# Re-timed softmax-sum, normalisation and projection schedule in the transformer block, with related tile-pool changes

A Trainium2 kernel in Tile, reviewed for correctness before it was run.

## The reference

~~~python
import numpy as np
import jax
import jax.numpy as jnp
def _softmax(x, axis=-1):
    return jax.nn.softmax(x, axis=axis)
def _gelu(x):
    return jax.nn.gelu(x, approximate=True)
def _silu(x):
    return jax.nn.silu(x)
def _sigmoid(x):
    return jax.nn.sigmoid(x)
def _layernorm(x, axis=-1, eps=1e-05):
    m = jnp.mean(x, axis=axis, keepdims=True)
    v = jnp.var(x, axis=axis, keepdims=True)
    return (x - m) / jnp.sqrt(v + eps)
def _scatter_add(tgt, idx, src, axis=0):
    return tgt.at[idx].add(src)
def _segment_sum(src, seg, n):
    return jax.ops.segment_sum(src, seg, n)
kernel_name = 'mk_cond_resid_d1_seqx_r2_696c7f'
def setup_inputs(seed: int=0):
    np.random.seed(seed)
    _w = jnp.asarray
    def _rec_inputs():
        import jax
        import jax.numpy as jnp
        _rk = jax.random.key(seed)
        x = 7.22e-05 + 1 * jax.random.normal(jax.random.fold_in(_rk, 1), (4, 1024, 512), jnp.float32)
        _lenS = 1024 - jax.random.randint(jax.random.fold_in(_rk, 7), (4,), 0, max(1, 1024 // 4) + 1, jnp.int32)
        _lenS2 = 1024 - jax.random.randint(jax.random.fold_in(_rk, 8), (4,), 0, max(1, 1024 // 4) + 1, jnp.int32)
        cond_256 = 0.000887014 + 1.03683 * jax.random.normal(jax.random.fold_in(_rk, 11), (4, 128), jnp.float32)
        return (x, cond_256)
    x, cond_256 = _rec_inputs()
    def _L0_cond_setup():
        import jax, jax.numpy as jnp
        import numpy as np
        D_MODEL = 512
        D_T = 128
        N_HEADS = 16
        HIDDEN = 4 * D_MODEL
        EPS = 1e-06
        def _tc_rmsnorm(x, t, gw, gb, bw, bb):
            g = (t @ gw.T + gb)[:, None, :]
            b = (t @ bw.T + bb)[:, None, :]
            inv_rms = jax.lax.rsqrt(jnp.mean(x * x, axis=-1, keepdims=True) + EPS)
            return g * x * inv_rms + b
        def _attention(x, Wq, Wk, Wv, Wo):
            B, L, D = x.shape
            H = N_HEADS
            dh = D // H
            scale = np.sqrt(dh).astype(np.float32)
            q = (x @ Wq.T).reshape(B, L, H, dh)
            k = (x @ Wk.T).reshape(B, L, H, dh)
            v = (x @ Wv.T).reshape(B, L, H, dh)
            attn = jnp.einsum('blhd,bmhd->bhlm', q, k) / scale
            p = jax.nn.softmax(attn, axis=-1)
            o = jnp.einsum('bhlm,bmhd->blhd', p, v).reshape(B, L, D)
            return o @ Wo.T
        def _swiglu(x, gate_w, hid_w, out_w):
            return jax.nn.silu(x @ gate_w.T) * (x @ hid_w.T) @ out_w.T
        key = jax.random.key(seed)
        ks = jax.random.split(key, 20)
        B, L = (8, 512)
        s_d = 1.0 / np.sqrt(D_MODEL)
        s_t = 1.0 / np.sqrt(D_T)
        s_h = 1.0 / np.sqrt(HIDDEN)
        return {'x': jax.random.normal(ks[0], (B, L, D_MODEL), jnp.float32), 't': jax.random.normal(ks[1], (B, D_T), jnp.float32), 'Wq': jax.random.normal(ks[2], (D_MODEL, D_MODEL), jnp.float32) * s_d, 'Wk': jax.random.normal(ks[3], (D_MODEL, D_MODEL), jnp.float32) * s_d, 'Wv': jax.random.normal(ks[4], (D_MODEL, D_MODEL), jnp.float32) * s_d, 'Wo': jax.random.normal(ks[5], (D_MODEL, D_MODEL), jnp.float32) * s_d, 'g1w': jax.random.normal(ks[6], (D_MODEL, D_T), jnp.float32) * s_t, 'g1b': jnp.ones((D_MODEL,), jnp.float32), 'b1w': jax.random.normal(ks[7], (D_MODEL, D_T), jnp.float32) * s_t, 'b1b': jnp.zeros((D_MODEL,), jnp.float32), 'g2w': jax.random.normal(ks[8], (D_MODEL, D_T), jnp.float32) * s_t, 'g2b': jnp.ones((D_MODEL,), jnp.float32), 'b2w': jax.random.normal(ks[9], (D_MODEL, D_T), jnp.float32) * s_t, 'b2b': jnp.zeros((D_MODEL,), jnp.float32), 'gate_w': jax.random.normal(ks[10], (HIDDEN, D_MODEL), jnp.float32) * s_d, 'hid_w': jax.random.normal(ks[11], (HIDDEN, D_MODEL), jnp.float32) * s_d, 'out_w': jax.random.normal(ks[12], (D_MODEL, HIDDEN), jnp.float32) * s_h}
    _L0_cond_all = _L0_cond_setup()
    _L0_cond_in = {k: v for k, v in _L0_cond_all.items() if k in ('Wq', 'Wk', 'Wv', 'Wo', 'g1w', 'g1b', 'b1w', 'b1b', 'g2w', 'g2b', 'b2w', 'b2b', 'gate_w', 'hid_w', 'out_w')}
    del _L0_cond_all
    return {'x': x, 'cond_256': cond_256, 'L0_cond_Wq': _L0_cond_in['Wq'], 'L0_cond_Wk': _L0_cond_in['Wk'], 'L0_cond_Wv': _L0_cond_in['Wv'], 'L0_cond_Wo': _L0_cond_in['Wo'], 'L0_cond_g1w': _L0_cond_in['g1w'], 'L0_cond_g1b': _L0_cond_in['g1b'], 'L0_cond_b1w': _L0_cond_in['b1w'], 'L0_cond_b1b': _L0_cond_in['b1b'], 'L0_cond_g2w': _L0_cond_in['g2w'], 'L0_cond_g2b': _L0_cond_in['g2b'], 'L0_cond_b2w': _L0_cond_in['b2w'], 'L0_cond_b2b': _L0_cond_in['b2b'], 'L0_cond_gate_w': _L0_cond_in['gate_w'], 'L0_cond_hid_w': _L0_cond_in['hid_w'], 'L0_cond_out_w': _L0_cond_in['out_w']}
def reference(x, cond_256, L0_cond_Wq, L0_cond_Wk, L0_cond_Wv, L0_cond_Wo, L0_cond_g1w, L0_cond_g1b, L0_cond_b1w, L0_cond_b1b, L0_cond_g2w, L0_cond_g2b, L0_cond_b2w, L0_cond_b2b, L0_cond_gate_w, L0_cond_hid_w, L0_cond_out_w):
    import jax
    import jax.numpy as jnp
    def _L0_cond_ref(x, t, Wq, Wk, Wv, Wo, g1w, g1b, b1w, b1b, g2w, g2b, b2w, b2b, gate_w, hid_w, out_w):
        import jax, jax.numpy as jnp
        import numpy as np
        D_MODEL = 512
        D_T = 128
        N_HEADS = 16
        HIDDEN = 4 * D_MODEL
        EPS = 1e-06
        def _tc_rmsnorm(x, t, gw, gb, bw, bb):
            g = (t @ gw.T + gb)[:, None, :]
            b = (t @ bw.T + bb)[:, None, :]
            inv_rms = jax.lax.rsqrt(jnp.mean(x * x, axis=-1, keepdims=True) + EPS)
            return g * x * inv_rms + b
        def _attention(x, Wq, Wk, Wv, Wo):
            B, L, D = x.shape
            H = N_HEADS
            dh = D // H
            scale = np.sqrt(dh).astype(np.float32)
            q = (x @ Wq.T).reshape(B, L, H, dh)
            k = (x @ Wk.T).reshape(B, L, H, dh)
            v = (x @ Wv.T).reshape(B, L, H, dh)
            attn = jnp.einsum('blhd,bmhd->bhlm', q, k) / scale
            p = jax.nn.softmax(attn, axis=-1)
            o = jnp.einsum('bhlm,bmhd->blhd', p, v).reshape(B, L, D)
            return o @ Wo.T
        def _swiglu(x, gate_w, hid_w, out_w):
            return jax.nn.silu(x @ gate_w.T) * (x @ hid_w.T) @ out_w.T
        x = x + _attention(_tc_rmsnorm(x, t, g1w, g1b, b1w, b1b), Wq, Wk, Wv, Wo)
        return x + _swiglu(_tc_rmsnorm(x, t, g2w, g2b, b2w, b2b), gate_w, hid_w, out_w)
    x = x + _L0_cond_ref(x, cond_256, L0_cond_Wq, L0_cond_Wk, L0_cond_Wv, L0_cond_Wo, L0_cond_g1w, L0_cond_g1b, L0_cond_b1w, L0_cond_b1b, L0_cond_g2w, L0_cond_g2b, L0_cond_b2w, L0_cond_b2b, L0_cond_gate_w, L0_cond_hid_w, L0_cond_out_w)
    return x
_drawn_inputs = setup_inputs
def setup_inputs(seed=0):
    import zlib
    import numpy as np
    out = dict(_drawn_inputs(seed))
    spreads = {'L0_cond_g1b': (1.0, 0.2),
     'L0_cond_b1b': (0.0, 0.1),
     'L0_cond_g2b': (1.0, 0.2),
     'L0_cond_b2b': (0.0, 0.1)}
    factors = {}
    for name, (base, spread) in spreads.items():
        noise = np.random.default_rng([zlib.crc32(name.encode()), seed]).standard_normal(out[name].shape)
        drawn = base * np.exp(spread * noise) if base else spread * noise
        out[name] = jnp.asarray(drawn.astype(out[name].dtype))
    for name, factor in factors.items():
        out[name] = (out[name] * factor).astype(out[name].dtype)
    return out
~~~

## The kernel before

This version passed the check below.

~~~python
import math
from collections import deque
from contextlib import ExitStack
import concourse.bass as bass
import concourse.tile as tile
from concourse import mybir
from concourse.masks import make_identity
from concourse._compat import with_exitstack
F32 = mybir.dt.float32
BF16 = mybir.dt.bfloat16
AF = mybir.ActivationFunctionType
ALU = mybir.AluOpType
AX = mybir.AxisListType
PSUM = bass.MemoryType.PSUM
P = 128
NB = 512
EPS = 1e-6
N_HEADS = 16
@with_exitstack
def tile_cond_transformer_block(
    ctx: ExitStack,
    tc: tile.TileContext,
    x: bass.AP,
    cond_t: bass.AP,
    mod_w: bass.AP,
    mod_b: bass.AP,
    kq_w: bass.AP,
    vo_w: bass.AP,
    gh_w: bass.AP,
    out_w: bass.AP,
    out: bass.AP,
):
    nc = tc.nc
    NBLK, _, C, _ = x.shape
    B = cond_t.shape[1]
    D = C * P
    NF = gh_w.shape[0]
    QB = NBLK // B
    L = QB * NB
    KT = L // P
    DH = D // N_HEADS
    HG = P // DH
    FG = 4
    HQ = 256
    QT = HQ // P
    UN = KT // 2
    RAW = 9
    PACE = 1.6
    FIRST = 1.75
    SCALE = 1.0 / math.sqrt(DH)
    const = ctx.enter_context(tc.tile_pool(name="const", bufs=1))
    sb = ctx.enter_context(tc.tile_pool(name="sb", bufs=1))
    ps_sc = ctx.enter_context(tc.tile_pool(name="ps_sc", bufs=1, space=PSUM))
    ps_av = ctx.enter_context(tc.tile_pool(name="ps_av", bufs=1, space=PSUM))
    ps = ctx.enter_context(tc.tile_pool(name="ps", bufs=3, space=PSUM))
    ident = const.tile([P, P], F32, tag="ident", name="ident")
    make_identity(nc, ident)
    ident_bf = const.tile([P, P], BF16, tag="ident_bf", name="ident_bf")
    make_identity(nc, ident_bf)
    ones_mean = const.tile([P, P], F32, tag="ones_mean", name="ones_mean")
    nc.vector.memset(ones_mean, 1.0 / D)
    ones_sum = const.tile([P, DH], F32, tag="ones_sum", name="ones_sum")
    nc.vector.memset(ones_sum, 1.0)
    eps = const.tile([P, 1], F32, tag="eps", name="eps")
    nc.vector.memset(eps, EPS)
    NP = 3 * HG
    split = [const.tile([P, QT, P], BF16, tag=f"split{i}", name=f"split{i}") for i in range(2)]
    for t in split:
        nc.vector.memset(t, 0.0)
    pick = const.tile([NP, HG], F32, tag="pick", name="pick")
    nc.vector.tensor_reduce(pick, ident[:NP, :NP].rearrange("p (h i) -> p h i", i=3), AX.X, ALU.add)
    select = const.tile([NP, HG, P], BF16, tag="select", name="select")
    nc.vector.tensor_copy(select, pick.unsqueeze(2).to_broadcast([NP, HG, P]))
    mod = const.tile([P, 4 * C, B], F32, tag="mod", name="mod")
    condT = const.tile([P, B], F32, tag="condT", name="condT")
    modb = const.tile([P, 4 * C], F32, tag="modb", name="modb")
    modw = sb.tile([P, 4 * D], F32, tag="b", name="modw", bufs=2)
    nc.scalar.dma_start(out=condT, in_=cond_t)
    nc.scalar.dma_start(out=modb, in_=mod_b)
    kq_s = {(b, hg): tc.dram_tile([P, 2, L], F32, name=f"kqs{b}_{hg}") for b in range(B) for hg in range(C)}
    v_s = [tc.dram_tile([P, C, KT, P], F32, name=f"vs{b}") for b in range(B)]
    inv_s = {}
    columns = [P]
    def mm(dst, w, moving, start: bool, stop: bool):
        n = columns[0]
        for k in range(0, P, n):
            nc.tensor.matmul(dst[k : k + n, :], w[:, k : k + n], moving, start=start, stop=stop)
    y, wkq, wv, wo, kq, v = {}, {}, {}, {}, {}, {}
    raw, rmax, shift, mT, av, acc, avs, oT = {}, {}, {}, {}, {}, {}, {}, {}
    x2, res, h, fw, ow = {}, {}, {}, {}, {}
    state = {}
    def norm_squares(dst, tag: str, k: int):
        sq = [sb.tile([P, NB], F32, tag="t", name=f"sq{tag}_{2 * k + i}", bufs=3) for i in range(2)]
        for i in range(2):
            nc.scalar.activation(sq[i], dst[:, 2 * k + i, :], AF.Square)
        if k == 0:
            state[tag] = sb.tile([P, NB], F32, tag="tot", name=f"tot{tag}", bufs=1)
            nc.vector.tensor_tensor(state[tag], sq[0], sq[1], ALU.add)
        else:
            for t in sq:
                nc.vector.tensor_tensor(state[tag], state[tag], t, ALU.add)
    def norm_root(tag: str):
        pm = ps.tile([P, NB], F32, tag="w", name=f"pm{tag}")
        mm(pm, ones_mean, state.pop(tag), True, True)
        inv = sb.tile([P, NB], F32, tag="inv", name=f"inv{tag}", bufs=1)
        nc.scalar.activation(inv, pm, AF.Sqrt, bias=eps)
        state[tag] = inv
    def compact(tag: str, t, rows: int, n: int):
        inv_s[tag] = tc.dram_tile([P // rows, n], F32, name=f"sums{tag}")
        nc.scalar.dma_start(out=inv_s[tag], in_=t[0:P:rows, :])
    def take(tag: str):
        src = inv_s.pop(tag)
        few = sb.tile([P, src.shape[0] * src.shape[1] // P], F32, tag="few", name=f"few{tag}", bufs=2)
        nc.scalar.dma_start(out=few, in_=src.rearrange("h (p c) -> (h p) c", c=few.shape[1]))
        state["few", tag] = few
    def invert(tag: str):
        few = state["few", tag]
        nc.vector.reciprocal(few, few)
    def put(tag: str):
        few = state.pop(("few", tag))
        inv_s[tag] = tc.dram_tile(list(few.shape), F32, name=f"invs{tag}")
        nc.scalar.dma_start(out=inv_s[tag], in_=few)
    def spread_inverse(tag: str, t, rows: int, n: int):
        src = inv_s.pop(tag).rearrange("(h p) c -> h (p c)", p=rows)
        for h in range(P // rows):
            nc.scalar.dma_start(
                out=t[h * rows : (h + 1) * rows, :], in_=src[h : h + 1, :].to_broadcast([rows, n])
            )
    def norm_compact(tag: str):
        compact(tag, state[tag], P, NB)
    def norm_spread(tag: str):
        spread_inverse(tag, state[tag], P, NB)
    def norm_scale(dst, tag: str, c: int):
        nc.vector.tensor_tensor(dst[:, c, :], dst[:, c, :], state[tag], ALU.mult)
    def norm_mod(which: int, b: int, dst, c: int):
        nc.scalar.activation(
            dst[:, c, :],
            dst[:, c, :],
            AF.Identity,
            bias=mod[:, (2 * which + 1) * C + c, b : b + 1],
            scale=mod[:, 2 * which * C + c, b : b + 1],
        )
    def norm_sum(dst, tag: str):
        pm = ps.tile([P, NB], F32, tag="w", name=f"pm{tag}")
        for c in range(C):
            sq = sb.tile([P, NB], F32, tag="t", name=f"sq{tag}_{c}", bufs=3)
            nc.scalar.activation(sq, dst[:, c, :], AF.Square)
            nc.tensor.matmul(pm, ones_mean, sq, start=(c == 0), stop=(c == C - 1))
        inv = sb.tile([P, NB], F32, tag="inv" if tag == "a0_0" else "tot", name=f"inv{tag}", bufs=1)
        nc.scalar.activation(inv, pm, AF.Sqrt, bias=eps)
        nc.vector.reciprocal(inv, inv)
        state[tag] = inv
    def norm_rest(which: int, b: int, dst, tag: str):
        for c in range(C):
            norm_scale(dst, tag, c)
            norm_mod(which, b, dst, c)
    def load_modw(which: int):
        cols = slice(which * 2 * D, (which + 1) * 2 * D)
        nc.sync.dma_start(out=modw[:, cols], in_=mod_w[:, cols])
    def load_y(b: int, half: int):
        t = sb.tile([P, C, NB], F32, tag="a", name=f"y{b}_{half}", bufs=3)
        for c in range(0, C, 1 if b == 0 else C):
            to = slice(c, c + 1 if b == 0 else C)
            nc.sync.dma_start(out=t[:, to, :], in_=x[b * QB + half][:, to, :])
        y[b, half] = t
    def load_wkq(hg: int):
        t = sb.tile([P, 2, C, P], F32, tag="fw", name=f"wkq{hg}", bufs=3)
        nc.sync.dma_start(out=t, in_=kq_w[hg])
        wkq[hg] = t
    def project_kq(b: int, hg: int, which: int, half: int):
        pp = ps.tile([P, NB], F32, tag="w", name=f"pkq{b}_{hg}_{which}_{half}")
        for c in range(C):
            mm(pp, wkq[hg][:, which, c, :], y[b, half][:, c, :], c == 0, c == C - 1)
        def evict():
            if (b, hg) == (0, 0) and (which, half) != (1, 1):
                at = which * L + half * NB
                t = kq[0][:, at : at + NB]
            else:
                t = sb.tile([P, NB], F32, tag="st", name=f"st{b}_{hg}_{which}_{half}", bufs=2)
            nc.scalar.activation(t, pp, AF.Copy, scale=SCALE if which else 1.0)
            nc.sync.dma_start(out=kq_s[b, hg][:, which, half * NB : (half + 1) * NB], in_=t)
        return evict
    def project_v(b: int, kt: int):
        half, col = divmod(kt * P, NB)
        pp = ps.tile([P, NB], F32, tag="w", name=f"pv{b}_{kt}")
        for c in range(C):
            mm(pp, y[b, half][:, c, col : col + P], wv[0][:, c, :], c == 0, c == C - 1)
        def evict():
            t = sb.tile([P, NB], F32, tag="st", name=f"sv{b}_{kt}", bufs=2)
            nc.scalar.copy(t, pp)
            nc.sync.dma_start(out=v_s[b][:, :, kt, :], in_=t.rearrange("p (a c) -> p a c", a=C))
        return evict
    def load_kq(m: int):
        n, hg = divmod(m, C)
        b, qb = divmod(n, QB)
        t = sb.tile([P, L + NB], F32, tag="kq", name=f"kq{m}", bufs=2)
        nc.sync.dma_start(out=t[:, :L], in_=kq_s[b, hg][:, 0, :])
        nc.sync.dma_start(out=t[:, L:], in_=kq_s[b, hg][:, 1, qb * NB : (qb + 1) * NB])
        kq[m] = t
    def load_v(m: int):
        n, hg = divmod(m, C)
        t = sb.tile([P, KT, P], F32, tag="v", name=f"v{m}", bufs=2)
        nc.sync.dma_start(out=t, in_=v_s[n // QB][:, hg, :, :])
        v[m] = t
    def scores(r: int):
        j, u = divmod(r, UN)
        m, qh = divmod(j, NB // HQ)
        t = kq[m]
        sc = ps_sc.tile([P, HG, 2, HQ], F32, tag="sc", name=f"sc{r}")
        q0 = L + qh * HQ
        for k in range(2):
            kt = 2 * u + k
            for i in range(HG):
                rows = slice(i * DH, (i + 1) * DH)
                nc.tensor.matmul(
                    sc[:, i, k, :], t[rows, kt * P : (kt + 1) * P], t[rows, q0 : q0 + HQ], start=True, stop=True
                )
        raw[r] = sb.tile([P, HG, 2, HQ], F32, tag="raw", name=f"raw{r}", bufs=RAW)
        state["sc", r] = sc
    def keep(r: int):
        nc.scalar.copy(raw[r], state.pop(("sc", r)))
    def running_max(r: int):
        j, u = divmod(r, UN)
        if u == 0:
            return
        if u == 1:
            rmax[j] = sb.tile([P, HG, 2, HQ], F32, tag="rmax", name=f"rmax{j}")
            nc.vector.tensor_tensor(rmax[j], raw[r - 1], raw[r], ALU.max)
        else:
            nc.vector.tensor_tensor(rmax[j], rmax[j], raw[r], ALU.max)
    def fold_max(j: int):
        t = rmax[j]
        nc.vector.tensor_tensor(t[:, :, 0, :], t[:, :, 0, :], t[:, :, 1, :], ALU.max)
    def max_T(j: int):
        pt = ps_sc.tile([P, HQ // P, HG, P], F32, tag="sc", name=f"mt{j}")
        for qt in range(HQ // P):
            for i in range(HG):
                nc.tensor.transpose(pt[:, qt, i, :], rmax[j][:, i, 0, qt * P : (qt + 1) * P], ident)
        state["mt", j] = pt
    def parts(j: int):
        top = sb.tile([P, HQ // P, HG], F32, tag="top", name=f"top{j}")
        nc.vector.tensor_reduce(top, state.pop(("mt", j)), AX.X, ALU.max)
        to = split[j % 2][:, :, :NP].rearrange("p a (h i) -> p a h i", i=3)
        nc.vector.tensor_scalar_mul(to[:, :, :, 0], top, -1.0)
        nc.vector.tensor_tensor(top, top, to[:, :, :, 0], ALU.add)
        nc.vector.tensor_scalar_mul(to[:, :, :, 1], top, -1.0)
        nc.vector.scalar_tensor_tensor(to[:, :, :, 2], top, -1.0, to[:, :, :, 1], ALU.mult, ALU.subtract)
    def parts_T(j: int):
        pt = ps.tile([P, HQ // P, P], BF16, tag="w", name=f"pt{j}")
        for qt in range(HQ // P):
            nc.tensor.transpose(pt[:, qt, :], split[j % 2][:, qt, :], ident_bf)
        mT[j] = sb.tile([NP, HQ], BF16, tag="mT", name=f"mT{j}", bufs=2)
        nc.scalar.copy(mT[j], pt[:NP, :, :].rearrange("p a b -> p (a b)"))
    def spread(j: int):
        shift[j] = sb.tile([P, HG, HQ], F32, tag="shift", name=f"shift{j}")
        t = mT.pop(j)
        for k in range(0, HG, 2):
            pp = ps.tile([P, 2, HQ], F32, tag="w", name=f"sp{j}_{k}")
            for i in range(2):
                nc.tensor.matmul(pp[:, i, :], select[:, k + i, :], t, start=True, stop=True)
            nc.scalar.copy(shift[j][:, k : k + 2, :], pp)
    def shifted(r: int):
        t = raw[r]
        nc.vector.tensor_tensor(
            t, t, shift[r // UN].unsqueeze(2).to_broadcast([P, HG, 2, HQ]), ALU.add
        )
    def exponential(r: int):
        nc.scalar.activation(raw[r], raw[r], AF.Exp)
    def weighted(r: int):
        j, u = divmod(r, UN)
        m = j // (NB // HQ)
        if u == 0:
            av[j] = ps_av.tile([P, HQ], F32, tag="av", name=f"av{j}")
        for k in range(2):
            kt = 2 * u + k
            for i in range(HG):
                nc.tensor.matmul(
                    av[j][i * DH : (i + 1) * DH, :],
                    v[m][:, kt, i * DH : (i + 1) * DH],
                    raw[r][:, i, k, :],
                    start=(kt == 0),
                    stop=(kt == KT - 1),
                )
    def accumulate(r: int):
        j, u = divmod(r, UN)
        if u == 0:
            acc[j] = raw[r]
        else:
            nc.gpsimd.dma_start(
                out=acc[j].rearrange("p h k q -> p (h k q)"),
                in_=raw[r].rearrange("p h k q -> p (h k q)"),
                accum_op=ALU.add,
            )
    def fold_sum(j: int):
        t = acc[j]
        nc.gpsimd.dma_start(out=t[:, :, 0, :], in_=t[:, :, 1, :], accum_op=ALU.add)
    def take_av(j: int):
        avs[j] = sb.tile([P, HQ], F32, tag="avs", name=f"avs{j}", bufs=2)
        nc.scalar.copy(avs[j], av.pop(j))
    def sums(j: int):
        total = ps.tile([P, HQ], F32, tag="w", name=f"sum{j}")
        a = acc.pop(j)
        for i in range(HG):
            nc.tensor.matmul(total[i * DH : (i + 1) * DH, :], ones_sum, a[:, i, 0, :], start=True, stop=True)
        state["sum", j] = total
    def sums_out(j: int):
        t = sb.tile([P, HQ], F32, tag="rec", name=f"total{j}", bufs=2)
        nc.scalar.copy(t, state.pop(("sum", j)))
        compact(f"s{j}", t, DH, HQ)
    def sums_in(j: int):
        t = sb.tile([P, HQ], F32, tag="rec", name=f"rec{j}", bufs=2)
        spread_inverse(f"s{j}", t, DH, HQ)
        state["rec", j] = t
    def inverse(j: int):
        rec = sb.tile([P, HQ], F32, tag="rec", name=f"rec{j}", bufs=2)
        nc.vector.reciprocal(rec, state.pop(("sum", j)))
        state["rec", j] = rec
    def normalize(j: int):
        m, qh = divmod(j, NB // HQ)
        n, hg = divmod(m, C)
        rec = state.pop(("rec", j))
        if qh == 0:
            oT[n, hg] = sb.tile([P, NB], F32, tag=f"oT{hg}", name=f"oT{m}")
        nc.vector.tensor_tensor(oT[n, hg][:, qh * HQ : (qh + 1) * HQ], avs.pop(j), rec, ALU.mult)
    def load_res(n: int):
        res[n] = sb.tile([P, C, NB], F32, tag="b", name=f"res{n}", bufs=2)
        nc.sync.dma_start(out=res[n], in_=x[n])
    def load_wo(n: int):
        t = sb.tile([P, C, D], F32, tag="a", name=f"wo{n}", bufs=3)
        nc.sync.dma_start(out=t, in_=vo_w[1])
        for d in range(C):
            wo[d] = t[:, :, d * P : (d + 1) * P]
    def project_out(n: int, d: int):
        if d == 0:
            x2[n] = sb.tile([P, C, NB], F32, tag="a", name=f"x2_{n}", bufs=3)
        if n == 0 and d % 2 == 0:
            t = sb.tile([P, C, 2 * P], F32, tag="fw", name=f"wo{n}_{d}", bufs=3)
            nc.sync.dma_start(out=t, in_=vo_w[1][:, :, d * P : (d + 2) * P])
            for i in range(2):
                wo[d + i] = t[:, :, i * P : (i + 1) * P]
        pp = ps.tile([P, NB], F32, tag="w", name=f"po{n}_{d}")
        for c in range(C):
            mm(pp, wo[d][:, c, :], oT[n, c], c == 0, c == C - 1)
        def evict():
            nc.vector.tensor_tensor(x2[n][:, d, :], pp, res[n][:, d, :], ALU.add)
            if n == NBLK - 1:
                nc.vector.tensor_tensor(res[n][:, d, :], res[n][:, d, :], x2[n][:, d, :], ALU.add)
        return evict
    def add_res(n: int):
        nc.gpsimd.dma_start(
            out=res[n].rearrange("p c q -> p (c q)"),
            in_=x2[n].rearrange("p c q -> p (c q)"),
            accum_op=ALU.add,
        )
    def load_f(n: int, f: int):
        t = sb.tile([P, 2, C, P], F32, tag="fw", name=f"fw{n}_{f}", bufs=3)
        nc.sync.dma_start(out=t, in_=gh_w[f])
        fw[n, f] = t
        t = sb.tile([P, D], F32, tag="ow", name=f"ow{n}_{f}", bufs=FG + 1)
        nc.sync.dma_start(out=t, in_=out_w[f])
        ow[n, f] = t
    def hidden(n: int, f: int, a: int):
        pp = ps.tile([P, NB], F32, tag="w", name=f"ph{n}_{f}_{a}")
        for c in range(C):
            mm(pp, fw[n, f][:, a, c, :], x2[n][:, c, :], c == 0, c == C - 1)
        def evict():
            if a == 0:
                t = sb.tile([P, NB], F32, tag="t", name=f"t{n}_{f}", bufs=3)
                nc.scalar.activation(t, pp, AF.Tanh, scale=0.5)
                h[n, f] = sb.tile([P, NB], F32, tag="h", name=f"h{n}_{f}", bufs=FG + 1)
                nc.vector.scalar_tensor_tensor(h[n, f], t, 1.0, pp, ALU.add, ALU.mult)
            else:
                nc.vector.tensor_tensor(h[n, f], pp, h[n, f], ALU.mult)
        return evict
    def contract(n: int, g: int, d: int):
        pp = ps.tile([P, NB], F32, tag="w", name=f"pc{n}_{g}_{d}")
        for k in range(FG):
            f = g * FG + k
            mm(pp, ow[n, f][:, d * P : (d + 1) * P], h[n, f], k == 0, k == FG - 1)
        def evict():
            r = res[n][:, d, :]
            nc.vector.scalar_tensor_tensor(r, pp, 0.5, r, ALU.mult, ALU.add)
            if g == NF // FG - 1:
                nc.sync.dma_start(out=out[n][:, d, :], in_=r)
        return evict
    NR = NBLK * C * (NB // HQ) * UN
    BS = C * (NB // HQ) * UN
    MS = BS // C
    pinned = {}
    first = deque()
    queue = deque()
    halfway = {}
    ended = {}
    def pin(g, fn, *a):
        pinned.setdefault(g, []).append((fn, a))
    def between(g, fn, *a):
        halfway.setdefault(g, []).append((fn, a))
    def after(g, fn, *a):
        ended.setdefault(g, []).append((fn, a))
    def chains_of(b: int, half: int):
        todo = []
        for hg in range(C):
            todo.append(((load_wkq, (hg,)), project_kq, (b, hg, 0, half)))
            todo.append((None, project_kq, (b, hg, 1, half)))
        for kt in range(half * KT // 2, (half + 1) * KT // 2):
            todo.append((None, project_v, (b, kt)))
        return todo
    def enqueue(g: int, load, fn, a):
        queue.append((g, load, fn, a))
    for kt in range(KT // 2, KT):
        enqueue(0, None, project_v, (0, kt))
    for hg in range(1, C):
        enqueue(0, (load_wkq, (hg,)), project_kq, (0, hg, 0, 0))
        enqueue(0, None, project_kq, (0, hg, 0, 1))
        enqueue(0, None, project_kq, (0, hg, 1, 0))
    for hg in range(C):
        enqueue(0, (load_wkq, (hg,)), project_kq, (0, hg, 1, 1))
    for b in range(1, B):
        for half in range(QB):
            s = math.ceil((len(queue) + 1) / FIRST)
            if s > BS + 11:
                s += 2
            tag = f"a{b}_{half}"
            pin(max(s - 11, 0), load_y, b, half)
            for k in range(2):
                after(s - 9 + k, lambda b=b, half=half, tag=tag, k=k: norm_squares(y[b, half], tag, k))
            between(s - 7, norm_root, tag)
            between(s - 7, norm_compact, tag)
            after(s - 7, take, tag)
            between(s - 6, invert, tag)
            after(s - 6, put, tag)
            between(s - 5, norm_spread, tag)
            for c in range(C):
                between(s - 4, lambda b=b, half=half, tag=tag, c=c: norm_scale(y[b, half], tag, c))
                after(s - 4 + c // 2, lambda b=b, half=half, c=c: norm_mod(0, b, y[b, half], c))
            for load, fn, a in chains_of(b, half):
                enqueue(s, load, fn, a)
    for n in range(NBLK):
        g0 = (n + 1) * BS
        pin(g0 - 2, load_res, n)
        if n:
            pin(g0 + 3, load_wo, n)
        for d in range(C):
            first.append((g0 + (10 if n < NBLK - 1 else 8), None, project_out, (n, d)))
        if n < NBLK - 1:
            tag = f"f{n}"
            after(g0 + 12, add_res, n)
            for k in range(2):
                after(g0 + 12 + k, lambda n=n, tag=tag, k=k: norm_squares(x2[n], tag, k))
            between(g0 + 14, norm_root, tag)
            between(g0 + 14, norm_compact, tag)
            after(g0 + 14, take, tag)
            between(g0 + 15, invert, tag)
            after(g0 + 15, put, tag)
            between(g0 + 16, norm_spread, tag)
            for c in range(C):
                after(g0 + 17 + c // 2, lambda n=n, tag=tag, c=c: norm_scale(x2[n], tag, c))
            for c in range(C):
                after(g0 + 18 + c // 2, lambda n=n, c=c: norm_mod(1, n // QB, x2[n], c))
            g1 = g0 + 20
        else:
            g1 = 1 << 20
        for g in range(NF // FG):
            for k in range(FG):
                for a in range(2):
                    load = None if a else (load_f, (n, g * FG + k))
                    enqueue(g1, load, hidden, (n, g * FG + k, a))
            for d in range(C):
                enqueue(g1, None, contract, (n, g, d))
    for m in range(1, NBLK * C):
        pin(m * MS - 2, load_kq, m)
    for m in range(NBLK * C):
        pin(m * MS + 4, load_v, m)
    loads = deque(load for _, load, _, _ in queue if load is not None)
    def fetch():
        if loads:
            load, a = loads.popleft()
            load(*a)
    def chain(g: int):
        q = first if first and first[0][0] <= g else queue
        if not q or q[0][0] > g:
            return None
        _, load, fn, a = q.popleft()
        if load is not None:
            fetch()
        return fn(*a)
    with tc.manual_schedule(
        engines={mybir.EngineType.PE, mybir.EngineType.DVE, mybir.EngineType.Activation, mybir.EngineType.Pool}
    ):
        load_y(0, 0)
        load_modw(0)
        load_wkq(0)
        load_y(0, 1)
        wv[0] = sb.tile([P, C, D], F32, tag="b", name="wv", bufs=2)
        nc.sync.dma_start(out=wv[0], in_=vo_w[0])
        load_modw(1)
        fetch()
        norm_sum(y[0, 0], "a0_0")
        def modulation(k: int):
            pm = ps.tile([P, 4 * C, B], F32, tag="w", name=f"pmod{k}")
            cols = slice(k * 2 * C, (k + 1) * 2 * C)
            for i in range(k * 2 * C, (k + 1) * 2 * C):
                nc.tensor.matmul(pm[:, i, :], modw[:, i * P : (i + 1) * P], condT, start=True, stop=True)
            nc.vector.tensor_tensor(
                mod[:, cols, :], pm[:, cols, :], modb[:, cols].unsqueeze(2).to_broadcast([P, 2 * C, B]), ALU.add
            )
        modulation(0)
        norm_rest(0, 0, y[0, 0], "a0_0")
        kq[0] = sb.tile([P, L + NB], F32, tag="kq", name="kq0", bufs=2)
        evicts = [project_kq(0, 0, which, 0) for which in range(2)]
        norm_sum(y[0, 1], "a0_1")
        for evict in evicts:
            evict()
        norm_rest(0, 0, y[0, 1], "a0_1")
        for kt in range(KT // 2):
            project_v(0, kt)()
            if kt == 0:
                modulation(1)
        project_kq(0, 0, 0, 1)()
        direct = NR // UN - 1
        late = None
        credit = 0.0
        g = 0
        while g < NR + 10 or pinned or ended:
            kind = g % UN
            r_x, r_v = g - UN - 1, g - UN - 2
            x_on, v_on = 0 <= r_x < NR, 0 <= r_v < NR
            j_m = g // UN - 1
            m_on = 0 <= j_m < NR // UN
            j_s = g // UN - 2
            s_on = 0 <= j_s < NR // UN
            j_n = g // UN - 3
            n_on = 0 <= j_n < NR // UN
            columns[0] = DH
            if g < NR:
                scores(g)
            if x_on and kind in (2, 3):
                shifted(r_x)
            if late is not None:
                late()
                late = None
            if kind == 0:
                if n_on and j_n >= direct:
                    inverse(j_n)
                if x_on:
                    shifted(r_x)
                if n_on:
                    if j_n >= direct:
                        normalize(j_n)
            if kind == 2 and n_on and j_n < direct:
                normalize(j_n)
            if kind == 0 and n_on and j_n < direct:
                take(f"s{j_n}")
            for fn, a in pinned.pop(g, []):
                fn(*a)
            if kind == 1 and m_on:
                spread(j_m)
            if g < NR:
                keep(g)
            if kind == 1 and x_on:
                shifted(r_x)
            if x_on:
                exponential(r_x)
            if v_on:
                weighted(r_v)
                accumulate(r_v)
            if kind == 2 and s_on:
                fold_sum(j_s)
            if kind == 1 and n_on and j_n < direct:
                sums_in(j_n)
            if kind == 1 and s_on:
                take_av(j_s)
            credit = min(credit + (FIRST if g < BS + 20 else PACE), 2.9)
            due = bool(first) and first[0][0] <= g
            evict = None
            if credit >= 1 or due or kind == 0:
                evict = chain(g)
                credit -= evict is not None
            if kind == 3 and s_on:
                sums(j_s)
                if j_s < direct:
                    sums_out(j_s)
            if g < NR:
                running_max(g)
            if evict is not None:
                evict()
            if kind == 3 and g < NR:
                fold_max(g // UN)
            for fn, a in halfway.pop(g, []):
                fn(*a)
            if kind == 0 and m_on:
                columns[0] = P
                max_T(j_m)
                parts(j_m)
            if credit >= 1 or due or kind == 0:
                late = chain(g)
                credit -= late is not None
            if kind == 0 and m_on:
                parts_T(j_m)
            if kind == 0 and n_on and j_n < direct:
                invert(f"s{j_n}")
                put(f"s{j_n}")
            columns[0] = DH
            for fn, a in ended.pop(g, []):
                fn(*a)
            g += 1
        columns[0] = P
        if late is not None:
            late()
        n = NBLK - 1
        held = sum(a[0] < n for _, _, _, a in queue)
        squares = []
        for c, tag in enumerate(("st", "st", "tot", "inv")):
            sq = sb.tile([P, NB], F32, tag=tag, name=f"sqf{n}_{c}", bufs=2 if tag == "st" else 1)
            nc.scalar.activation(sq, x2[n][:, c, :], AF.Square)
            squares.append(sq)
        for _ in range(2):
            chain(1 << 30)()
        pm = ps.tile([P, NB], F32, tag="w", name=f"pmf{n}")
        for c in range(C):
            nc.tensor.matmul(pm, ones_mean, squares[c], start=(c == 0), stop=(c == C - 1))
        inv = sb.tile([P, NB], F32, tag="tot", name=f"invf{n}", bufs=1)
        nc.scalar.activation(inv, pm, AF.Sqrt, bias=eps)
        nc.vector.reciprocal(inv, inv)
        state[f"f{n}"] = inv
        for _ in range(2, held):
            chain(1 << 30)()
        norm_rest(1, n // QB, x2[n], f"f{n}")
        while first or queue:
            chain(1 << 30)()
def kernel(**inputs):
    import numpy as np
    import concourse.bacc as bacc
    from concourse.bass_utils import run_bass_kernel_spmd
    given = {k.removeprefix("L0_cond_"): np.asarray(a) for k, a in inputs.items()}
    x = given["x"]
    B, L, D = x.shape
    C = D // P
    NF = given["gate_w"].shape[0] // P
    NBLK = B * L // NB
    norms = ("g1", "b1", "g2", "b2")
    def inputs_first(w):
        return w.reshape(-1, P, C, P).transpose(0, 3, 2, 1)
    arrays = {
        "x": x.reshape(NBLK, NB, C, P).transpose(0, 3, 2, 1),
        "cond_t": given["cond_256"].T,
        "mod_w": np.concatenate([given[f"{n}w"].T for n in norms], axis=1),
        "mod_b": np.concatenate([given[f"{n}b"].reshape(C, P) for n in norms], axis=0).T,
        "kq_w": np.stack([inputs_first(given["Wk"]), inputs_first(given["Wq"])], axis=2),
        "vo_w": np.stack([given[w].reshape(D, C, P).transpose(2, 1, 0) for w in ("Wv", "Wo")]),
        "gh_w": np.stack([inputs_first(given["gate_w"]), inputs_first(given["hid_w"])], axis=2),
        "out_w": given["out_w"].reshape(D, NF, P).transpose(1, 2, 0),
    }
    arrays = {f"in_{k}": np.ascontiguousarray(a) for k, a in arrays.items()}
    nc = bacc.Bacc("TRN2", target_bir_lowering=False, num_devices=1)
    args = [
        nc.dram_tensor(k, a.shape, mybir.dt.from_np(a.dtype), kind="ExternalInput").ap() for k, a in arrays.items()
    ]
    args.append(nc.dram_tensor("out", arrays["in_x"].shape, F32, kind="ExternalOutput").ap())
    with tile.TileContext(nc) as tc:
        tile_cond_transformer_block(tc, *args)
    got = run_bass_kernel_spmd(nc, [arrays], core_ids=[0]).results[0]["out"]
    return got.transpose(0, 3, 2, 1).reshape(B, L, D)
~~~

## The change

The change gives each step of the softmax-denominator round trip (compact, take, invert, put, spread) its own schedule slot, so the in-order Activation queue waits less on DMAs. `normalize` therefore runs one chunk later, and the output projection, the second norm and the feed-forward start are moved back to match. The first norm of later batches takes its reciprocal directly on the full tile instead of going through DRAM. One pace, `PACE`, now drives all background chains; `avs` gets a third buffer and `modb` borrows the `shift` slot to pay for it.

~~~diff
--- before.py
+++ after.py
@@ -45,9 +45,8 @@
     QT = HQ // P
     UN = KT // 2
     RAW = 9
     PACE = 1.6
-    FIRST = 1.75
     SCALE = 1.0 / math.sqrt(DH)
     const = ctx.enter_context(tc.tile_pool(name="const", bufs=1))
     sb = ctx.enter_context(tc.tile_pool(name="sb", bufs=1))
     ps_sc = ctx.enter_context(tc.tile_pool(name="ps_sc", bufs=1, space=PSUM))
@@ -72,9 +71,9 @@
     select = const.tile([NP, HG, P], BF16, tag="select", name="select")
     nc.vector.tensor_copy(select, pick.unsqueeze(2).to_broadcast([NP, HG, P]))
     mod = const.tile([P, 4 * C, B], F32, tag="mod", name="mod")
     condT = const.tile([P, B], F32, tag="condT", name="condT")
-    modb = const.tile([P, 4 * C], F32, tag="modb", name="modb")
+    modb = sb.tile([P, 4 * C], F32, tag="shift", name="modb")
     modw = sb.tile([P, 4 * D], F32, tag="b", name="modw", bufs=2)
     nc.scalar.dma_start(out=condT, in_=cond_t)
     nc.scalar.dma_start(out=modb, in_=mod_b)
     kq_s = {(b, hg): tc.dram_tile([P, 2, L], F32, name=f"kqs{b}_{hg}") for b in range(B) for hg in range(C)}
@@ -294,9 +293,9 @@
     def fold_sum(j: int):
         t = acc[j]
         nc.gpsimd.dma_start(out=t[:, :, 0, :], in_=t[:, :, 1, :], accum_op=ALU.add)
     def take_av(j: int):
-        avs[j] = sb.tile([P, HQ], F32, tag="avs", name=f"avs{j}", bufs=2)
+        avs[j] = sb.tile([P, HQ], F32, tag="avs", name=f"avs{j}", bufs=3)
         nc.scalar.copy(avs[j], av.pop(j))
     def sums(j: int):
         total = ps.tile([P, HQ], F32, tag="w", name=f"sum{j}")
         a = acc.pop(j)
@@ -416,21 +415,17 @@
     for hg in range(C):
         enqueue(0, (load_wkq, (hg,)), project_kq, (0, hg, 1, 1))
     for b in range(1, B):
         for half in range(QB):
-            s = math.ceil((len(queue) + 1) / FIRST)
-            if s > BS + 11:
+            s = math.ceil((len(queue) + 1) / PACE)
+            if s > BS + 14:
                 s += 2
             tag = f"a{b}_{half}"
-            pin(max(s - 11, 0), load_y, b, half)
+            pin(max(s - 10, 0), load_y, b, half)
             for k in range(2):
-                after(s - 9 + k, lambda b=b, half=half, tag=tag, k=k: norm_squares(y[b, half], tag, k))
-            between(s - 7, norm_root, tag)
-            between(s - 7, norm_compact, tag)
-            after(s - 7, take, tag)
-            between(s - 6, invert, tag)
-            after(s - 6, put, tag)
-            between(s - 5, norm_spread, tag)
+                after(s - 8 + k, lambda b=b, half=half, tag=tag, k=k: norm_squares(y[b, half], tag, k))
+            between(s - 6, norm_root, tag)
+            after(s - 5, lambda tag=tag: nc.vector.reciprocal(state[tag], state[tag]))
             for c in range(C):
                 between(s - 4, lambda b=b, half=half, tag=tag, c=c: norm_scale(y[b, half], tag, c))
                 after(s - 4 + c // 2, lambda b=b, half=half, c=c: norm_mod(0, b, y[b, half], c))
             for load, fn, a in chains_of(b, half):
@@ -440,25 +435,25 @@
         pin(g0 - 2, load_res, n)
         if n:
             pin(g0 + 3, load_wo, n)
         for d in range(C):
-            first.append((g0 + (10 if n < NBLK - 1 else 8), None, project_out, (n, d)))
+            first.append((g0 + (14 if n < NBLK - 1 else 8), None, project_out, (n, d)))
         if n < NBLK - 1:
             tag = f"f{n}"
-            after(g0 + 12, add_res, n)
+            after(g0 + 17, add_res, n)
             for k in range(2):
-                after(g0 + 12 + k, lambda n=n, tag=tag, k=k: norm_squares(x2[n], tag, k))
-            between(g0 + 14, norm_root, tag)
-            between(g0 + 14, norm_compact, tag)
-            after(g0 + 14, take, tag)
-            between(g0 + 15, invert, tag)
-            after(g0 + 15, put, tag)
-            between(g0 + 16, norm_spread, tag)
+                after(g0 + 16 + k, lambda n=n, tag=tag, k=k: norm_squares(x2[n], tag, k))
+            between(g0 + 18, norm_root, tag)
+            between(g0 + 18, norm_compact, tag)
+            after(g0 + 19, take, tag)
+            between(g0 + 21, invert, tag)
+            after(g0 + 21, put, tag)
+            between(g0 + 23, norm_spread, tag)
             for c in range(C):
-                after(g0 + 17 + c // 2, lambda n=n, tag=tag, c=c: norm_scale(x2[n], tag, c))
+                after(g0 + 24 + c // 2, lambda n=n, tag=tag, c=c: norm_scale(x2[n], tag, c))
             for c in range(C):
-                after(g0 + 18 + c // 2, lambda n=n, c=c: norm_mod(1, n // QB, x2[n], c))
-            g1 = g0 + 20
+                after(g0 + 25 + c // 2, lambda n=n, c=c: norm_mod(1, n // QB, x2[n], c))
+            g1 = g0 + 27
         else:
             g1 = 1 << 20
         for g in range(NF // FG):
             for k in range(FG):
@@ -516,9 +511,9 @@
             project_v(0, kt)()
             if kt == 0:
                 modulation(1)
         project_kq(0, 0, 0, 1)()
-        direct = NR // UN - 1
+        direct = NR // UN - 2
         late = None
         credit = 0.0
         g = 0
         while g < NR + 10 or pinned or ended:
@@ -546,12 +541,16 @@
                     shifted(r_x)
                 if n_on:
                     if j_n >= direct:
                         normalize(j_n)
-            if kind == 2 and n_on and j_n < direct:
-                normalize(j_n)
-            if kind == 0 and n_on and j_n < direct:
+            j_o = g // UN - 4
+            o_on = 0 <= j_o < direct
+            if kind == 2 and o_on:
+                normalize(j_o)
+            if kind == 1 and n_on and j_n < direct:
                 take(f"s{j_n}")
+            if kind == 3 and n_on and j_n < direct:
+                put(f"s{j_n}")
             for fn, a in pinned.pop(g, []):
                 fn(*a)
             if kind == 1 and m_on:
                 spread(j_m)
@@ -565,13 +564,13 @@
                 weighted(r_v)
                 accumulate(r_v)
             if kind == 2 and s_on:
                 fold_sum(j_s)
-            if kind == 1 and n_on and j_n < direct:
-                sums_in(j_n)
+            if kind == 0 and o_on:
+                sums_in(j_o)
             if kind == 1 and s_on:
                 take_av(j_s)
-            credit = min(credit + (FIRST if g < BS + 20 else PACE), 2.9)
+            credit = min(credit + (PACE), 2.9)
             due = bool(first) and first[0][0] <= g
             evict = None
             if credit >= 1 or due or kind == 0:
                 evict = chain(g)
@@ -596,11 +595,10 @@
                 late = chain(g)
                 credit -= late is not None
             if kind == 0 and m_on:
                 parts_T(j_m)
-            if kind == 0 and n_on and j_n < direct:
+            if kind == 2 and n_on and j_n < direct:
                 invert(f"s{j_n}")
-                put(f"s{j_n}")
             columns[0] = DH
             for fn, a in ended.pop(g, []):
                 fn(*a)
             g += 1
~~~

## The check

The check is the build for the chip, then a run in the instruction-level simulator with its race detector on. The run must end, and the outputs must be finite and agree with the reference within bounds. The ways it can end:

A. it passes
B. a data race: two accesses to the same memory (SBUF, PSUM or DRAM) that nothing orders, a PSUM bank conflict among them
C. a semaphore race: a wait that different increments can meet, or an increment or clear that is not ordered with a wait and can change what the wait sees
D. deadlock or hang: instructions wait on each other for ever, whether the build finds the cycle, the simulator stops, or the run times out
E. NaN or inf turns up in an output or on the way
F. wrong values: finite, but they differ from the reference by more than the check allows
G. a read of memory that was never written or still holds another tile's data, or an access out of bounds
H. the build refuses the kernel: no space, an operand or instruction that the hardware rules do not allow, or a check of the builder such as low-precision accumulation
I. the chip stops the program with an error

## The review, before the run

Constants: NBLK=8, C=4, UN=4, BS=32, NR=256, 64 chunks j. PE, DVE, Activation and Pool run in code order. A hang therefore needs a tile whose slot is freed only by code that comes later on an in-order engine. A stale read needs a load that the code places before its store.

**Softmax sums.** For chunk j, `sums_out` is at g=4j+11, `take` at 4j+13, `invert` at the end of 4j+14, `put` at 4j+15, `sums_in` at 4j+16 and `normalize` at 4j+18. Every pop of `inv_s` and `state` follows its store. `direct` is 62, so j=61 finishes at g=262, and j=62 and 63 use `inverse` at 260 and 264. The loop runs through 265, so none is dropped.

- `avs`: written at 4j+9, read at 4j+18. Three are live at 4j+17, and `bufs=3` covers that.
- `rec`: first writes go total(j+1) at 4j+15, rec(j) at 4j+16, total(j+2) at 4j+19. rec(j) is freed at 4j+18, so two slots suffice. At g=260 rec(62) and rec(61) coexist, while total(61) and rec(60) are already done.
- `few`: the `f{n}` tile lives from g0+19 to g0+21 and overlaps only the chunk tile taken at g0+21. Two are live, with two slots.
- `sum62` stays in a "w" bank from 259 to 260 alongside one chain; three banks exist.

**Output projection.** The last chunk of block n normalises at g0+14, before `chain(g)` in that step. `first` opens at g0+14, and `due` forces two chains per step, so d=3 issues at g0+15. The single-slot `oT0` is rewritten at g0+18. The d=3 evict runs at the start of g0+16. `norm_squares` k=1 and `add_res` run at the end of g0+17, after all of `x2`. For n=7, 264 follows `normalize(63)` in the same step.

**First norms.** With PACE 1.6, s is 12, 19, 27, 34, 42, 51. `tot` spans s-8 to s-6 and `inv` spans s-6 to s-4, so neighbours never overlap. `a3_1` ends with `inv` at 47, and `f0` starts `tot` at 48 and `inv` at 50. The in-place reciprocal sits between `norm_root` and `norm_scale`, and all rows of `inv` are equal, so the values match the old path.

**Slower pace against loads.** Walking the credit, queue index 6 (Q of head group 1) issues and evicts at g=4; `load_kq(1)` is at 6. Index 3 (last `project_v` of batch 0) is at g=2; `load_v(0)` is at 4. Later loads have more room.

**Tag "a", three slots.** Loads come at 2, 9, 17, 24, 32, 41, then `x2_0` at 46. The slots they need free at 8, 10, 18, 26, 33 and 40. Later blocks hold at most two `x2` tiles and one `wo`.

**Tag "b".** `wv` is last read by the chain at g=58; `load_res(1)` is at 62. Each block needs 52 chains while 32 steps give 51.2, so the feed-forward drifts. Its last contracts fall near 91, 123, 156, 188, 220 and 253, against reloads at 94, 126, 158, 190, 222 and 254. This is tight but ordered, and the SP loads are outside the manual order in any case.

**Tag "fw".** `wo0_2` is written at g=47 while `wkq3` is needed until index 72 at g=48. It takes the slot of `wo0_0`, last read at g=46. The `raw` ring of nine, with its long-lived `acc` tile, already relies on free-pool rather than rotating slots in the version that passed.

**`modb` in `shift`.** It is read only by `modulation(0)` and `modulation(1)` in the prelude. `spread(0)` first rewrites the slot at g=5.

**Space.** My sum is 208992 bytes for `sb` plus 3808 for `const`, 212800 in all. The SBUF page of the Trainium skill gives about 208 KiB usable, or 212992. The fit is very close, and any hidden constants could matter. Moving `modb` saves 64 bytes, which is consistent with fitting. PSUM still uses 4+1+3 banks.

The least trusted place is the SBUF total, followed by slot order around g=46 to 59.

Chances: A 86%, B 1%, C 1%, D 5%, E 1%, F 1%, G 1%, H 4%, I 0%.

Forecast: A

## The result

The version passed the check. It also gave the right result on a Trainium2 chip.

## An earlier try

An earlier version of this change was refused by the build:

~~~text
ValueError: Not enough space for pool "sb" with 204.09375 kb per partition, max_allocated=0 in MemoryType.SB. There was 204.0625 kb per partition left
  Pool allocated at kernel.py:51
  line 659, in kernel: tile_cond_transformer_block(tc, *args)
~~~

From that version to this one:

~~~diff
--- before.py
+++ after.py
@@ -72,7 +72,7 @@
     nc.vector.tensor_copy(select, pick.unsqueeze(2).to_broadcast([NP, HG, P]))
     mod = const.tile([P, 4 * C, B], F32, tag="mod", name="mod")
     condT = const.tile([P, B], F32, tag="condT", name="condT")
-    modb = const.tile([P, 4 * C], F32, tag="modb", name="modb")
+    modb = sb.tile([P, 4 * C], F32, tag="shift", name="modb")
     modw = sb.tile([P, 4 * D], F32, tag="b", name="modw", bufs=2)
     nc.scalar.dma_start(out=condT, in_=cond_t)
     nc.scalar.dma_start(out=modb, in_=mod_b)
~~~

## Which parts matter

Each of these was run through the same check:

- the change without its part at lines 49 to 49 (from `FIRST = 1.75`) of the kernel before: passed the check
- the change without its part at lines 76 to 298 (from `modb = const.tile([P, 4 * C], F32, tag="modb", name="modb")`) of the kernel before: deadlocked ("DeadlockException: Deadlock detected! / Tile ow0_5_4779 (needed by I-4780, InstDMACopy from kernel.py::359) is waiting for a slot of tag 'ow' of pool 'sb' (bufs=5); all of that tag's slots are held by ow0_0_4019, ow0_1_4286, ow0_2_4369, ow0_3_4455, ow0_4_4555. / Tile res1_4492 (needed by I-4493, InstDMACopy from kernel.py::326) is waiting for a slot of tag 'b' of pool 'sb' (bufs=2); all of that tag's slots are held by res0_2242, wv_137.")

## Why

**Third `avs` buffer: decided by a run.** `take_av(j)` writes `avs[j]` on Activation at g=4j+9. The change moves its only reader, `normalize(j_o)` on DVE, from 4j+14 to 4j+18. `take_av(j+2)` runs at 4j+17, so three tiles are live there, and the fourth write at 4j+21 comes after the release. `bufs=3` is exactly enough.

Without the part at lines 76 to 298, `avs` has two slots, and that run deadlocked.

- Counted from the code, the first closed cycle is at g=49. There Activation reaches `take_av(10)`, which needs the slot of `avs(8)`.
- Later in code order, at the end of the same step, `norm_squares(x2[n], tag, k)` with n=0, k=1 puts Squares on Activation and adds that read them on DVE.
- Later still, at g=50, DVE reaches `normalize(8)`, which frees that slot.
- Activation therefore waits at `take_av(10)` for `normalize(8)`. DVE stands before `normalize(8)`, at adds that need Squares queued behind `take_av(10)`.

The message names `ow` and `b`, not `avs`, but it fits. `wv_137` is still held, and its last `project_v` is gated by s=51. `ow0_0` to `ow0_4` are held, and the `contract` chains that read them follow `hidden` chains gated by g1=59. Both sets of readers come later in code than the stall at g=49, so they look like effects of the stall.

That part also moves `modb`, which cannot explain the deadlock: in `const` it has storage of its own and shares no slot.

**Space: decided by the earlier try.** With `modb` in `const`, `sb` needed 204.09375 kb and 204.0625 kb was left, a shortage of 32 bytes per partition. The third `avs` tile costs 1024 bytes. Moving `modb` frees 64 bytes, and the `shift` tag does not grow because its `[P, HG, HQ]` F32 tile is 4096 bytes. That leaves 32 bytes spare.

The loan is safe because `shift` has one slot and both readers, `modulation(0)` and `modulation(1)`, stand in the prelude. `spread(0)` first rewrites the slot at g=5. A `modulation(1)` placed after `spread(0)` would put the slot's release behind its next use (not run).

**The tail.** `direct = NR // UN - 2` gives 62. Chunk 61 normalises at g=262, and chunks 62 and 63 use `inverse` at 260 and 264. With the old value, chunk 62 would wait for g=266, while the loop ends after 265. `normalize(63)` would then index a missing `oT[7, 3]` (not run).

**Output projection.** The last chunk of block n normalises at g0+14, before `chain(g)` in that step, and `first` now opens at g0+14. With the old g0+10, `project_out` would read the half of `oT[n, 3]` not yet written in code order (not run). The fourth eviction is at the start of g0+16, before the `norm_squares` and `add_res` calls that read it.

**First norms.** The reciprocal at the end of s-5 follows `norm_root` at s-6 and precedes `norm_scale` at s-4, so the in-place update is ordered. `ones_mean` makes all rows of `inv` equal, so the DRAM round trip could be dropped without changing what is computed.

**`FIRST`.** Keeping its definition also passed, because nothing reads it any more.

**Not settled.** No run restores `avs` to two slots alone, or changes `direct`, the g0 offsets or the pace. The exact step of the deadlock comes from reading the code.

## On a chip

The result states that this version also gave the right result on a Trainium2 chip, so one open point is other DMA timings. The Trainium skill's page "DMA: Bandwidth & Descriptors" says an accumulating DMA can lose another write that lands between its read and its write. `accumulate`, `fold_sum` and `add_res` therefore depend on their generated waits in every run, and no repeated chip runs are shown.

## The review in hindsight

The forecast was right. Two counts carried it: "Three are live at 4j+17, and `bufs=3` covers that", and the `sb` total of 208992 bytes. That total equals the tool's 204.09375 kb exactly. The run with two `avs` slots deadlocked, so the first count was the one that mattered most. Naming the SBUF total as the least trusted place was also right.

The space argument has a real flaw. It compared 212800 with "about 208 KiB usable, or 212992", which suggests 192 bytes spare. By the refused build, 204.0625 kb was left after a `const` pool of 3872 bytes, so only 212832 bytes were available to the two pools and the spare is 32.

The same comparison would have accepted the refused version, whose total of 212864 is also below 212992. "Moving `modb` saves 64 bytes, which is consistent with fitting" therefore does not prove a fit. The code offered a hint: a 64-byte constant moved into a borrowed slot suggests that those bytes were needed.

The review also left unsaid what two `avs` slots would do. Following Activation from `take_av(10)` at g=49 to the Squares behind it would have shown a cycle, not merely a stall.

## What to carry to other kernels

When a reader moves later in a hand-ordered schedule, recount the live tiles of its tag at the writer's next turns. Then check whether the releasing engine must first pass work that waits on the stalled one; here two slots deadlocked and three passed. A deadlock message may list only tags that starved afterwards, so look for the first missing release in code order. When a pool is nearly full, settle the fit with the builder's own figure: 32 bytes decided it here, and a rounded capacity would have accepted the refused version.
